# A change to a kernel

A Trainium2 kernel in Tile for eight cores. Each change is traced through the code before it is run; then its result is given, and at the end why.

## The inputs

From the reference program:

~~~python
kernel_name = 'mk_decoder_postln_d1_seqx_r4_8a495b'
~~~

The reference program's inputs, by name, type and shape, before any split over the cores:

~~~text
x: bfloat16 [4, 512, 256]
ctx_1024: bfloat16 [4, 1601, 256]
L0_attn_in_proj_w: bfloat16 [768, 256]
L0_attn_in_proj_b: bfloat16 [768]
L0_attn_out_proj_w: bfloat16 [256, 512]
L0_attn_out_proj_b: bfloat16 [256]
L0_attn_dyn_w: bfloat16 [240, 256]
L0_attn_dyn_b: bfloat16 [240]
L0_xattn_w_q: bfloat16 [256, 1024]
L0_xattn_w_kv: bfloat16 [256, 2048]
L0_xattn_w_out: bfloat16 [1024, 256]
L0_xattn_b_out: bfloat16 [256]
L0_ffn_Wg: bfloat16 [256, 8]
L0_ffn_W1: bfloat16 [8, 256, 512]
L0_ffn_b1: bfloat16 [8, 512]
L0_ffn_W2: bfloat16 [8, 512, 256]
L0_ffn_b2: bfloat16 [8, 256]
~~~

## The kernel

This version passes the check below.

~~~python
import concourse.bass as bass
import concourse.tile as tile
from concourse import mybir
from concourse.masks import make_identity
from concourse.kernels.custom_comms.mesh import tile_mesh_allgather_device
F32 = mybir.dt.float32
BF = mybir.dt.bfloat16
AF = mybir.ActivationFunctionType
ALU = mybir.AluOpType
AX = mybir.AxisListType
PSUM = bass.MemoryType.PSUM
EPS = 1e-5
NK = 1601
NKT = 13
GROUPS = [[0, 1], [2, 3]]
UNITS = [(0, 0), (0, 1), (1, 1), (1, 0)]
ALL = [list(range(8))]
def input_shard_spec():
    return {
        "x": (None, "hbm", None),
        "ctx_1024": (("core_a", "core_b"), None, None),
        "L0_xattn_w_q": (None, "hbm"),
    }
def kernel(tc, ins, outs):
    nc = tc.nc
    with (
        tc.tile_pool(name="const", bufs=1) as cp,
        tc.tile_pool(name="work", bufs=2) as wp,
        tc.tile_pool(name="pt", bufs=5) as pp,
        tc.tile_pool(name="psS", bufs=2, space=PSUM) as psS,
        tc.tile_pool(name="psO", bufs=1, space=PSUM) as psO,
        tc.tile_pool(name="psM", bufs=2, space=PSUM) as psM,
    ):
        with tc.manual_schedule(engines={mybir.EngineType.PE, mybir.EngineType.SP, mybir.EngineType.Pool}):
            body(tc, nc, ins, outs, cp, wp, pp, psS, psO, psM)
def body(tc, nc, ins, outs, cp, wp, pp, psS, psO, psM):
    out = outs[0]
    x = ins["x"]
    ctx = ins["ctx_1024"]
    act = nc.scalar.copy
    dve = nc.vector.tensor_copy
    ident = cp.tile([128, 128], BF, name="ident")
    make_identity(nc, ident[:])
    ones0 = cp.tile([128, 128], BF, name="ones0")
    nc.vector.memset(ones0[:], 0.0)
    nc.vector.memset(ones0[0:1, :], 1.0)
    brow = cp.tile([128, 1584], BF, name="brow")
    nc.vector.memset(brow[:], 0.0)
    epst = cp.tile([128, 1], F32, name="epst")
    nc.vector.memset(epst[:], EPS)
    xT = cp.tile([128, 2, 1024], BF, name="xT")
    xTo = cp.tile([128, 2, 256], BF, name="xTo")
    xo = cp.tile([128, 2, 256], BF, name="xo")
    wiT = cp.tile([128, 2, 768], BF, name="wiT")
    dyT = cp.tile([128, 2, 304], BF, name="dyT")
    woT = cp.tile([128, 4, 256], BF, name="woT")
    cT = cp.tile([128, 2, 1616], BF, name="cT")
    dysel = cp.tile([64, 256], BF, name="dysel")
    clast = cp.tile([1, 256], BF, name="clast")
    wo = cp.tile([128, 2, 512], BF, name="wo")
    wop = cp.tile([128, 2, 512], BF, name="wop")
    bvp = cp.tile([128, 2], BF, name="bvp")
    wkv = cp.tile([128, 2, 1024], BF, name="wkv")
    wq = cp.tile([128, 2, 512], BF, name="wq")
    wout = cp.tile([128, 8, 256], BF, name="wout")
    wg = cp.tile([128, 2, 8], BF, name="wg")
    w1 = cp.tile([128, 2, 8, 512], BF, name="w1")
    w2 = cp.tile([128, 4, 8, 256], BF, name="w2")
    b1n = cp.tile([32, 128], BF, name="b1n")
    b2 = cp.tile([128, 256], BF, name="b2")
    dw = ins["L0_attn_dyn_w"]
    db = ins["L0_attn_dyn_b"]
    bi = ins["L0_attn_in_proj_b"]
    p_act = nc.scalar.partition_id()
    t_act = p_act // 2
    h_act = p_act % 2
    h_sp = nc.sync.partition_id() % 2
    p_dve = nc.vector.partition_id()
    nc.sync.dma_start_transpose(xT[:], x[:, :, :].flatten_outer_dims())
    nc.scalar.dma_start(xo[:], x[bass.ds(t_act, 1), :, :].rearrange("o (q p) c -> p (o q) c", p=128))
    nc.sync.dma_start_transpose(wiT[:], ins["L0_attn_in_proj_w"][:, :])
    nc.scalar.dma_start(dysel[:], dw[:, :].rearrange("(h k) c -> h k c", k=15)[:, bass.ds(7 - t_act, 4), :])
    nc.scalar.dma_start(brow[0:1, 0:768], bi[:].unsqueeze(0))
    nc.scalar.dma_start(brow[0:1, 768:1008], db[:].unsqueeze(0))
    nc.scalar.dma_start(
        brow[0:1, 1008:1072].rearrange("p (h k) -> p h k", k=4),
        db[:].rearrange("(h k) -> h k", k=15)[:, bass.ds(7 - t_act, 4)].unsqueeze(0),
    )
    nc.sync.dma_start_transpose(dyT[:, :, 0:240], dw[:, :])
    nc.scalar.dma_start(bvp[:], bi[512:768].rearrange("(c p) -> p c", p=128))
    nc.sync.dma_start_transpose(cT[:, :, 0:1600], ctx[0, 0:1600, :])
    wkvv = ins["L0_xattn_w_kv"][:, :].rearrange("(k p) (a h c) -> p k a h c", p=128, a=2, h=2)
    for a in range(2):
        for k in range(2):
            nc.scalar.dma_start(wkv[:, k, a * 512 : (a + 1) * 512], wkvv[:, k, a, bass.ds(h_act, 1), :])
    nc.scalar.dma_start(wo[:], ins["L0_attn_out_proj_w"][:, :].rearrange("(a p) c -> p a c", p=128))
    nc.scalar.preload_act_table_set("natural_log_exp_and_others")
    nc.sync.dma_start(clast[:], ctx[0, 1600:1601, :])
    nc.sync.dma_start(brow[0:1, 1072:1328], ins["L0_attn_out_proj_b"][:].unsqueeze(0))
    nc.sync.dma_start(brow[0:1, 1328:1584], ins["L0_xattn_b_out"][:].unsqueeze(0))
    nc.sync.dma_start(wq[:], ins["L0_xattn_w_q"][:, :].rearrange("(k p) c -> p k c", p=128))
    woutv = ins["L0_xattn_w_out"][:, :].rearrange("(g k p) c -> p g k c", p=128, g=2)
    nc.sync.dma_start(wout[:, 0:4, :], woutv[:, bass.ds(h_sp, 1), :, :].rearrange("p g k c -> p (g k) c"))
    nc.sync.dma_start(wout[:, 4:8, :], woutv[:, bass.ds(1 - h_sp, 1), :, :].rearrange("p g k c -> p (g k) c"))
    for a in range(2):
        for g in range(2):
            nc.gpsimd.tensor_copy(
                wop[:, a, g * 256 : (g + 1) * 256].rearrange("p (d h) -> p d h", h=16),
                wo[:, a, g * 256 : (g + 1) * 256].rearrange("p (h d) -> p d h", d=16),
            )
    iota8 = cp.tile([128, 8], F32, name="iota8")
    nc.gpsimd.iota(iota8[:], pattern=[[1, 8]], base=0, channel_multiplier=0, allow_small_or_imprecise_dtypes=True)
    vaug = cp.tile([128, NKT, 8, 65], BF, name="vaug")
    nc.gpsimd.memset(vaug[:, 12], 0.0)
    nc.gpsimd.memset(vaug[:, :, :, 64:65], 1.0)
    PR = []
    for i in range(2):
        t = cp.tile([128, 512], BF, name=f"PR{i}")
        nc.gpsimd.memset(t[:], 0.0)
        PR.append(t)
    nc.gpsimd.memset(b2[:], 0.0)
    def ffn_loads():
        nc.sync.dma_start(wg[:], ins["L0_ffn_Wg"][:, :].rearrange("(k p) c -> p k c", p=128))
        nc.sync.dma_start(b1n[:], ins["L0_ffn_b1"][:, :].rearrange("e (k p) -> (e k) p", p=128))
        nc.sync.dma_start(b2[0:8, :], ins["L0_ffn_b2"][:, :])
        for e in range(0, 8, 2):
            for i in range(2):
                nc.sync.dma_start(w1[:, :, e + i, :], ins["L0_ffn_W1"][e + i].rearrange("(k p) h -> p k h", p=128))
            for i in range(2):
                nc.sync.dma_start(w2[:, :, e + i, :], ins["L0_ffn_W2"][e + i].rearrange("(k p) d -> p k d", p=128))
    ffn_loads()
    def transpose(o, i):
        nc.tensor.transpose(o, i, ident[0 : i.shape[0], 0 : i.shape[0]])
    def mtile():
        return psM.tile([128, 512], F32, name="m")
    def mtileb():
        return psM.tile([128, 1024], BF, name="m")
    mm = nc.tensor.matmul
    vTo = cp.tile([128, 2, 256], BF, name="vTo")
    bvf = cp.tile([128, 2], F32, name="bvf")
    lg = [cp.tile([128, 19, 16], F32, name=f"lg{q}") for q in range(2)]
    qd = [cp.tile([128, 16, 16], BF, name=f"qd{q}") for q in range(2)]
    kvd = [cp.tile([128, 4, 2, 16, 16], BF, name=f"kvd{q}") for q in range(2)]
    W = [cp.tile([128, 2, 4, 16], BF, name=f"W{q}") for q in range(2)]
    prods = {}
    x1 = [cp.tile([128, 256], F32, name=f"x1_{q}") for q in range(2)]
    x1T = {(q, o): cp.tile([128, 256], BF, name=f"x1T{q}{o}") for q in range(2) for o in range(2)}
    QT = {u: cp.tile([128, 4, 128], BF, name=f"QT{u[0]}{u[1]}") for u in UNITS}
    KT = cp.tile([128, 4, NK], BF, name="KT")
    On = {u: cp.tile([128, 520], BF, name=f"On{u[0]}{u[1]}") for u in UNITS}
    OT = [cp.tile([128, 8, 128], BF, name=f"OT{q}") for q in range(2)]
    rx = [cp.tile([128, 8, 256], BF, name=f"rx{q}") for q in range(2)]
    rO = [cp.tile([128, 8, 520], BF, name=f"rO{q}") for q in range(2)]
    rY = [cp.tile([128, 8, 256], BF, name=f"rY{q}") for q in range(2)]
    Op = [cp.tile([128, 520], BF, name=f"Op{q}") for q in range(2)]
    def exchange(dst, src):
        tile_mesh_allgather_device(tc, dst[:], src[:], "R p f -> S p R f", replica_groups=ALL)
    def x1_in(q):
        dve(x1T[q, 1][:], rx[q][:].rearrange("p (a b) f -> p a b f", b=2)[:, bass.ds(p_dve // 2, 1), bass.ds(1 - p_dve % 2, 1), :].rearrange("p a b f -> p (a b f)"))
    def O_in(q):
        dve(Op[q][:], rO[q][:].rearrange("p (a b) f -> p a b f", b=2)[:, bass.ds(p_dve // 2, 1), bass.ds(1 - p_dve % 2, 1), :].rearrange("p a b f -> p (a b f)"))
    def prep1():
        pst = mtileb()
        for k in range(2):
            for pt in range(2):
                transpose(pst[:, (k * 2 + pt) * 128 : (k * 2 + pt + 1) * 128], xo[:, pt, k * 128 : (k + 1) * 128])
        dve(xTo[:], pst[:, 0:512].rearrange("p (k c) -> p k c", k=2))
    def prep2():
        pst = mtileb()
        for k in range(2):
            transpose(pst[:, k * 64 : (k + 1) * 64], dysel[:, k * 128 : (k + 1) * 128])
        dve(dyT[:, :, 240:304], pst[:, 0:128].rearrange("p (k c) -> p k c", k=2))
        dve(bvf[:], bvp[:])
    def prep3():
        pst = mtileb()
        for c in range(4):
            for a in range(2):
                transpose(pst[:, c * 256 + a * 128 : c * 256 + (a + 1) * 128], wop[:, a, c * 128 : (c + 1) * 128])
        dve(woT[:], pst[:].rearrange("p (c e) -> p c e", c=4))
    def prep4():
        pst = mtileb()
        for k in range(2):
            transpose(pst[:, 2 * k : 2 * k + 1], clast[:, k * 128 : (k + 1) * 128])
        dve(cT[:, :, 1600:1601], pst[:, 0:4].rearrange("p (k c) -> p k c", k=2)[:, :, 0:1])
    def vproj_own():
        ps = mtile()
        for c in range(2):
            for k in range(2):
                mm(ps[:, c * 256 : (c + 1) * 256], wiT[:, k, 512 + c * 128 : 640 + c * 128], xTo[:, k, :], start=(c == 0 and k == 0), stop=(k == 1), skip_group_check=True)
        for c in range(2):
            nc.vector.tensor_scalar(vTo[:, c, :], ps[:, c * 256 : (c + 1) * 256], bvf[:, c : c + 1], None, op0=ALU.add)
    def a_q(q, eng):
        ps = mtile()
        for k in range(2):
            mm(ps[:, 0:256], xTo[:, k, q * 128 : (q + 1) * 128], wiT[:, k, 0:256], start=(k == 0), stop=False)
        mm(ps[:, 0:256], ones0[:], brow[:, 0:256], start=False, stop=True)
        eng(qd[q][:].rearrange("p d h -> p h d"), ps[:, 0:256].rearrange("p (h d) -> p h d", d=16))
    def a_kv(q, s, eng):
        ps = mtile()
        mm(ps[:, 256:512], ones0[:], brow[:, 512:768], start=True, stop=False, skip_group_check=True)
        for k in range(2):
            mm(ps[:], xT[:, k, s * 256 + q * 128 : s * 256 + (q + 1) * 128], wiT[:, k, 256:768], start=False, stop=(k == 1), skip_group_check=True)
        eng(kvd[q][:, s].rearrange("p a d h -> p a h d"), ps[:].rearrange("p (a h d) -> p a h d", a=2, d=16))
    def a_lg(q, eng):
        ps = mtile()
        for k in range(2):
            mm(ps[:, 0:304], vTo[:, k, q * 128 : (q + 1) * 128], dyT[:, k, :], start=(k == 0), stop=False)
        mm(ps[:, 0:304], ones0[:], brow[:, 768:1072], start=False, stop=True)
        eng(lg[q][:, 0:15, :].rearrange("p k h -> p h k"), ps[:, 0:240].rearrange("p (h k) -> p h k", k=15))
        eng(lg[q][:, 15:19, :].rearrange("p k h -> p h k"), ps[:, 240:304].rearrange("p (h k) -> p h k", k=4))
    def a_conv_softmax(q):
        l = lg[q]
        mx = wp.tile([128, 16], F32, name="mx")
        nc.vector.tensor_reduce(mx[:], l[:, 0:15, :].rearrange("p k h -> p h k"), axis=AX.X, op=ALU.max)
        nc.vector.tensor_sub(l[:], l[:], mx[:].unsqueeze(1).to_broadcast([128, 19, 16]))
        nc.scalar.activation(l[:], l[:], AF.Exp)
        zc = wp.tile([128, 16], F32, name="zc")
        nc.vector.tensor_reduce(zc[:], l[:, 0:15, :].rearrange("p k h -> p h k"), axis=AX.X, op=ALU.add)
        nc.vector.reciprocal(zc[:], zc[:])
        nc.vector.tensor_mul(W[q][:, 1], l[:, 15:19, :], zc[:].unsqueeze(1).to_broadcast([128, 4, 16]))
    def a_attn(q):
        prod = wp.tile([128, 4, 256], BF, name="prod")
        sc = wp.tile([128, 4, 16], F32, name="sc")
        nc.vector.tensor_mul(
            prod[:],
            kvd[q][:, :, 0].rearrange("p s d h -> p s (d h)"),
            qd[q][:].rearrange("p d h -> p (d h)").unsqueeze(1).to_broadcast([128, 4, 256]),
        )
        nc.vector.tensor_reduce(sc[:], prod[:].rearrange("p s (d h) -> p s h d", h=16), axis=AX.X, op=ALU.add)
        ma = wp.tile([128, 16], F32, name="ma")
        nc.vector.tensor_reduce(ma[:], sc[:].rearrange("p s h -> p h s"), axis=AX.X, op=ALU.max)
        nc.vector.tensor_sub(sc[:], sc[:], ma[:].unsqueeze(1).to_broadcast([128, 4, 16]))
        nc.scalar.activation(sc[:], sc[:], AF.Exp, scale=0.25)
        za = wp.tile([128, 16], F32, name="za")
        nc.vector.tensor_reduce(za[:], sc[:].rearrange("p s h -> p h s"), axis=AX.X, op=ALU.add)
        nc.vector.reciprocal(za[:], za[:])
        nc.vector.tensor_mul(W[q][:, 0], sc[:], za[:].unsqueeze(1).to_broadcast([128, 4, 16]))
    def a_prod(q, g):
        prod = wp.tile([128, 4, 16, 16], BF, name=f"prod2_{g}")
        nc.vector.tensor_mul(prod[:], kvd[q][:, :, 1], W[q][:, g].unsqueeze(2).to_broadcast([128, 4, 16, 16]))
        prods[q, g] = prod
    catT = [cp.tile([128, 4, 128], BF, name=f"catT{q}") for q in range(2)]
    def a_sum(q, g, eng):
        ps = mtile()
        prod = prods[q, g]
        for c in range(2):
            for s in range(4):
                mm(
                    ps[:, c * 128 : (c + 1) * 128],
                    prod[:, s, c * 8 : (c + 1) * 8, :].rearrange("p d h -> p (d h)"),
                    ident[:],
                    start=(c == 0 and s == 0), stop=(s == 3), skip_group_check=True,
                )
        eng(catT[q][:, g * 2 : g * 2 + 2, :], ps[:, 0:256].rearrange("p (c t) -> p c t", c=2))
    def layernorm(y, outs_):
        st = wp.tile([128, 6], F32, name="st")
        mv = wp.tile([128, 2], F32, name="mv")
        rs = wp.tile([128, 1], F32, name="rs")
        nc.vector.bn_stats(st[:], y)
        nc.vector.bn_aggr(mv[:], st[:])
        nc.scalar.activation(rs[:], mv[:, 1:2], AF.Ln, bias=epst[:])
        nc.scalar.activation(rs[:], rs[:], AF.Exp, scale=-0.5)
        for o in outs_:
            nc.vector.tensor_scalar(o, y, mv[:, 0:1], rs[:], op0=ALU.subtract, op1=ALU.mult)
    def a_out(q):
        ps = mtile()
        for c in range(4):
            mm(ps[:, 0:256], catT[q][:, c, :], woT[:, c, :], start=(c == 0), stop=False)
        mm(ps[:, 0:256], ones0[:], brow[:, 1072:1328], start=False, stop=True)
        y = wp.tile([128, 256], F32, name="y1")
        xb = wp.tile([128, 256], BF, name="x1b")
        nc.vector.tensor_add(y[:], ps[:, 0:256], xo[:, q])
        layernorm(y[:], [xb[:], x1[q][:]])
        return xb
    def to_T(dst, src):
        pst = mtileb()
        for k in range(2):
            transpose(pst[:, k * 128 : (k + 1) * 128], src[:, k * 128 : (k + 1) * 128])
        dve(dst, pst[:, 0:256])
    def qproj(u):
        ps = mtile()
        for i in range(4):
            for k in range(2):
                mm(ps[:, i * 128 : (i + 1) * 128], wq[:, k, i * 128 : (i + 1) * 128], x1T[u][:, k * 128 : (k + 1) * 128], start=(i == 0 and k == 0), stop=(k == 1), skip_group_check=True)
        dve(QT[u][:], ps[:].rearrange("p (h t) -> p h t", h=4))
    def kproj(hp, b, eng):
        ps = psS.tile([128, 2, 512], F32, name="s")
        n = 0
        for j in range(2):
            c0 = b * 1024 + j * 512
            m = min(512, NK - c0)
            n += m
            for k in range(2):
                mm(ps[:, j, 0:m], wkv[:, k, hp * 128 : (hp + 1) * 128], cT[:, k, c0 : c0 + m], start=(k == 0), stop=(k == 1))
        eng(KT[:, hp, b * 1024 : b * 1024 + n], ps[:].rearrange("p j c -> p (j c)")[:, 0:n])
    def vproj(b, eng):
        ps = psS.tile([128, 2, 512], F32, name="s")
        kts = [kt for kt in (2 * b, 2 * b + 1) if kt < NKT]
        n = min(128, NK - kts[0] * 128)
        for j, kt in enumerate(kts):
            for k in range(2):
                mm(ps[0:n, j, :], cT[:, k, kt * 128 : kt * 128 + n], wkv[:, k, 512:1024], start=(k == 0), stop=(k == 1))
        m = len(kts)
        eng(vaug[0:n, kts[0] : kts[0] + m, :, 0:64], ps[0:n, 0:m, :].rearrange("p j (h d) -> p j h d", d=64))
    chunks = []
    for u in UNITS:
        for gi, grp in enumerate(GROUPS):
            for hi, hp in enumerate(grp):
                for b in range(3):
                    chunks.append((u, gi, [(hp, hi, kt) for kt in range(4 * b, 4 * b + 4)], hi == 0 and b == 0, False))
            chunks.append((u, gi, [(hp, hi, 12) for hi, hp in enumerate(grp)], False, True))
    ptile = {}
    oacc = {}
    def S(g):
        u, gi, items, first, rem = chunks[g]
        n = 65 if rem else 128
        ps = psS.tile([128, 2, 512], F32, name="s")
        for i, (hp, hi, kt) in enumerate(items):
            for j in range(2):
                mm(ps[0:n, j, i * 128 : (i + 1) * 128], KT[64 * j : 64 * j + 64, hp, kt * 128 : kt * 128 + n], QT[u][64 * j : 64 * j + 64, hp, :], start=True, stop=True)
        w = 128 * len(items)
        P = PR[gi][:].rearrange("p (j w) -> p j w", j=2) if rem else pp.tile([128, 2, 512], BF, name="P")
        nc.scalar.activation(P[0:n, :, 0:w], ps[0:n, :, 0:w], AF.Exp, scale=0.125)
        ptile[g] = P
    def AV(g):
        u, gi, items, first, rem = chunks[g]
        if first:
            oacc[u, gi] = [psO.tile([128, 4, 65], F32, name=f"o{r}") for r in range(2)]
        ot = oacc[u, gi]
        P = ptile[g]
        for i, (hp, hi, kt) in enumerate(items):
            for j in range(2):
                for r in range(2):
                    mm(
                        ot[r][:, hi * 2 + j, :],
                        P[64 * r : 64 * r + 64, j, i * 128 : (i + 1) * 128],
                        vaug[64 * r : 64 * r + 64, kt, hp * 2 + j, :],
                        start=(first and i == 0 and j == 0), stop=rem, skip_group_check=True,
                    )
        if rem:
            osb = wp.tile([128, 4, 65], F32, name="osb")
            rl = wp.tile([128, 4, 1], F32, name="rl")
            dve(osb[:], ot[0][:])
            nc.vector.tensor_add(osb[:], ot[1][:], osb[:])
            nc.vector.reciprocal(rl[:], osb[:, :, 64:65])
            nc.vector.tensor_mul(
                On[u][:, gi * 256 : (gi + 1) * 256].rearrange("p (h d) -> p h d", d=64),
                osb[:, :, 0:64],
                rl[:].to_broadcast([128, 4, 64]),
            )
            dve(On[u][:, 512 + gi * 4 : 516 + gi * 4], osb[:, :, 64])
    def oT(q, own):
        src = On[q, 0] if own else Op[q]
        pst = mtileb()
        for i in range(4):
            transpose(pst[:, i * 128 : (i + 1) * 128], src[:, i * 128 : (i + 1) * 128])
        o = 0 if own else 4
        dve(OT[q][:, o : o + 4, :], pst[:, 0:512].rearrange("p (h t) -> p h t", t=128))
    b1T = cp.tile([128, 32], F32, name="b1T")
    x2T = [cp.tile([128, 256], BF, name=f"x2T{q}") for q in range(2)]
    x2 = [cp.tile([128, 256], F32, name=f"x2_{q}") for q in range(2)]
    score = [cp.tile([128, 8], F32, name=f"score{q}") for q in range(2)]
    scb = [cp.tile([128, 128], BF, name=f"scb{q}") for q in range(2)]
    acc = [cp.tile([128, 256], F32, name=f"acc{q}") for q in range(2)]
    yo = [cp.tile([128, 256], BF, name=f"yo{q}") for q in range(2)]
    for q in range(2):
        nc.gpsimd.memset(scb[q][:], 0.0)
    hTs = {}
    x2bs = {}
    def f_b1():
        pst = mtileb()
        transpose(pst[:, 0:32], b1n[:])
        dve(b1T[:], pst[:, 0:32])
    def f_out(q):
        ps = mtile()
        for hp in range(8):
            mm(ps[:, 0:256], OT[q][:, hp, :], wout[:, hp, :], start=(hp == 0), stop=False)
        mm(ps[:, 0:256], ones0[:], brow[:, 1328:1584], start=False, stop=True)
        y = wp.tile([128, 256], F32, name="y2")
        xb = wp.tile([128, 256], BF, name="x2b")
        nc.vector.tensor_add(y[:], ps[:, 0:256], x1[q][:])
        layernorm(y[:], [xb[:], x2[q][:]])
        x2bs[q] = xb
    def f_gate(q):
        ps = mtile()
        for k in range(2):
            mm(ps[:, 0:8], x2T[q][:, k * 128 : (k + 1) * 128], wg[:, k, :], start=(k == 0), stop=(k == 1))
        gl = wp.tile([128, 8], F32, name="gl")
        dve(gl[:], ps[:, 0:8])
        m8 = wp.tile([128, 8], F32, name="m8")
        ix = wp.tile([128, 8], mybir.dt.uint32, name="ix")
        nc.vector.max(m8[:], gl[:])
        nc.vector.max_index(ix[:], m8[:], gl[:])
        ixf = wp.tile([128, 2], F32, name="ixf")
        dve(ixf[:], ix[:, 0:2])
        dd = wp.tile([128, 2], F32, name="dd")
        nc.vector.tensor_sub(dd[:, 1:2], m8[:, 1:2], m8[:, 0:1])
        nc.scalar.activation(dd[:, 1:2], dd[:, 1:2], AF.Exp)
        nc.vector.tensor_scalar(dd[:, 0:1], dd[:, 1:2], 1.0, None, op0=ALU.add)
        nc.vector.reciprocal(dd[:, 0:1], dd[:, 0:1])
        nc.vector.tensor_mul(dd[:, 1:2], dd[:, 1:2], dd[:, 0:1])
        s1 = wp.tile([128, 2, 8], F32, name="s1")
        for i in range(2):
            nc.vector.tensor_scalar(s1[:, i], iota8[:], ixf[:, i : i + 1], dd[:, i : i + 1], op0=ALU.is_equal, op1=ALU.mult)
        nc.vector.tensor_add(score[q][:], s1[:, 0], s1[:, 1])
        dve(scb[q][:, 0:8], score[q][:])
    def f_b2(q):
        pst = mtileb()
        transpose(pst[:, 0:128], scb[q][:])
        scT = wp.tile([128, 128], BF, name="scT")
        dve(scT[:], pst[:, 0:128])
        ps = mtile()
        mm(ps[:, 0:256], scT[:], b2[:], start=True, stop=True)
        nc.vector.tensor_add(acc[q][:], ps[:, 0:256], x2[q][:])
    def f_h(q, e, alloc, nact):
        ps = alloc()
        for m in range(4):
            for k in range(2):
                mm(ps[:, m * 128 : (m + 1) * 128], w1[:, k, e, m * 128 : (m + 1) * 128], x2T[q][:, k * 128 : (k + 1) * 128], start=(m == 0 and k == 0), stop=(k == 1), skip_group_check=True)
        hT = wp.tile([128, 4, 128], BF, name="hT")
        for m in range(4):
            b = b1T[:, e * 4 + m : e * 4 + m + 1]
            if m < nact:
                nc.scalar.activation(hT[:, m, :], ps[:, m * 128 : (m + 1) * 128], AF.Relu, bias=b)
            else:
                nc.vector.tensor_scalar(hT[:, m, :], ps[:, m * 128 : (m + 1) * 128], b, 0.0, op0=ALU.add, op1=ALU.max)
        hTs[q, e] = hT
    def f_y(q, e, alloc):
        ps = alloc()
        hT = hTs[q, e]
        for m in range(4):
            mm(ps[:, 0:256], hT[:, m, :], w2[:, m, e, :], start=(m == 0), stop=(m == 3))
        nc.vector.scalar_tensor_tensor(acc[q][:], ps[:, 0:256], score[q][:, e : e + 1], acc[q][:], op0=ALU.mult, op1=ALU.add)
    def f_fin(q):
        layernorm(acc[q][:], [yo[q][:]])
    ov = out[:, :, :].rearrange("t (h q p) c -> p (t h) q c", h=2, p=128)
    def finish(q):
        f_fin(q)
        exchange(rY[q], yo[q])
        nc.sync.dma_start(ov[:, 0:4, q, :], rY[q][:, 0:4, :])
        nc.scalar.dma_start(ov[:, 4:8, q, :], rY[q][:, 4:8, :])
    prep1()
    prep2()
    vproj_own()
    a_lg(0, act)
    a_q(0, act)
    for s in range(4):
        a_kv(0, s, act)
    a_conv_softmax(0)
    a_attn(0)
    a_prod(0, 1)
    prep4()
    for hp in range(4):
        for b in range(2):
            kproj(hp, b, act)
    prep3()
    a_prod(0, 0)
    a_sum(0, 1, act)
    for b in range(3):
        vproj(b, act)
    a_sum(0, 0, act)
    xb = a_out(0)
    for b in range(3, 7):
        vproj(b, act)
    to_T(x1T[0, 0][:], xb)
    exchange(rx[0], x1T[0, 0])
    qproj((0, 0))
    fill = {}
    def at(g, fn, *a):
        fill.setdefault(g, []).append((fn, a))
    state = {}
    at(0, a_lg, 1, dve)
    at(0, a_q, 1, dve)
    for s in range(4):
        at(2 + 2 * (s // 2), a_kv, 1, s, dve)
    at(4, a_conv_softmax, 1)
    at(4, a_attn, 1)
    at(5, a_prod, 1, 1)
    at(5, a_prod, 1, 0)
    at(6, x1_in, 0)
    at(8, qproj, (0, 1))
    at(12, a_sum, 1, 1, dve)
    at(12, a_sum, 1, 0, dve)
    at(14, lambda: state.__setitem__("xb", a_out(1)))
    at(17, lambda: to_T(x1T[1, 0][:], state["xb"]))
    at(18, exchange, rx[1], x1T[1, 0])
    at(18, qproj, (1, 0))
    at(22, x1_in, 1)
    at(24, qproj, (1, 1))
    at(19, oT, 0, True)
    at(30, exchange, rO[0], On[0, 1])
    at(34, f_b1)
    at(35, O_in, 0)
    at(36, oT, 0, False)
    at(37, f_out, 0)
    at(40, lambda: to_T(x2T[0][:], x2bs[0]))
    at(41, f_gate, 0)
    at(43, f_b2, 0)
    at(44, exchange, rO[1], On[1, 1])
    for e in range(8):
        at(41 + 2 * (e // 1), f_h, 0, e, mtile, 0)
        at(43 + 2 * (e // 1), f_y, 0, e, mtile)
    at(48, O_in, 1)
    at(50, oT, 1, False)
    at(58, finish, 0)
    NCH = len(chunks)
    S(0)
    S(1)
    for g in range(NCH):
        if g + 2 < NCH:
            S(g + 2)
        for fn, a in fill.pop(g, []):
            fn(*a)
        if g >= 1:
            AV(g - 1)
    AV(NCH - 1)
    for g in sorted(fill):
        for fn, a in fill[g]:
            fn(*a)
    oT(1, True)
    f_out(1)
    to_T(x2T[1][:], x2bs[1])
    f_gate(1)
    def stile():
        return psS.tile([128, 512], F32, name="s")
    f_h(1, 0, stile, 2)
    f_h(1, 1, stile, 2)
    f_b2(1)
    for e in range(8):
        f_y(1, e, mtile)
        if e + 2 < 8:
            f_h(1, e + 2, stile, 2)
    finish(1)
~~~

## The check

Each version is built for the chip and then run in the instruction-level simulator with its race detector on. The run must end, and the outputs must be finite and agree with the reference within bounds. A version can fail by a data race, a semaphore race, a deadlock, NaN or inf, wrong values, a read of memory that it has not written, or a refusal by the build. The simulator fills memory that was never written with NaN and refuses most reads of bytes that still belong to an earlier tile. Tile gives a tile its slot at its first write; tiles of one tag take their slots in the order in which the code first writes them, while other ready work may be reordered; a deadlock over slots is found when the kernel is built. The race detector takes semaphore waits and drains, with what follows from them, as order. Queue order serves between TensorE's matmuls and transposes, except in the row-tile case below; on another engine it does not order a compute instruction's write after an earlier compute instruction's read, whatever the distance. It also counts as data races, when nothing orders them, two engines on one PSUM bank and 32-partition quadrant, reads included; two matmuls from different row tiles of one tiling mode into one bank and quadrant; and two Pool instructions in which different Q7 cores both read or both write the same 16 partitions, the cores being counted from each operand's start partition. A wait on an engine's compute instruction covers its earlier compute instructions. Most reads of SBUF or PSUM bytes last written under another tensor's name are refused, padding included.

## Change 1, to the kernel above

~~~diff
--- before.py
+++ after.py
@@ -27,13 +27,14 @@
         tc.tile_pool(name="const", bufs=1) as cp,
         tc.tile_pool(name="work", bufs=2) as wp,
         tc.tile_pool(name="pt", bufs=5) as pp,
+        tc.tile_pool(name="ht", bufs=4) as hp_,
         tc.tile_pool(name="psS", bufs=2, space=PSUM) as psS,
         tc.tile_pool(name="psO", bufs=1, space=PSUM) as psO,
         tc.tile_pool(name="psM", bufs=2, space=PSUM) as psM,
     ):
         with tc.manual_schedule(engines={mybir.EngineType.PE, mybir.EngineType.SP, mybir.EngineType.Pool}):
-            body(tc, nc, ins, outs, cp, wp, pp, psS, psO, psM)
-def body(tc, nc, ins, outs, cp, wp, pp, psS, psO, psM):
+            body(tc, nc, ins, outs, cp, wp, pp, hp_, psS, psO, psM)
+def body(tc, nc, ins, outs, cp, wp, pp, hp_, psS, psO, psM):
     out = outs[0]
     x = ins["x"]
     ctx = ins["ctx_1024"]
@@ -44,6 +45,8 @@
     ones0 = cp.tile([128, 128], BF, name="ones0")
     nc.vector.memset(ones0[:], 0.0)
     nc.vector.memset(ones0[0:1, :], 1.0)
+    wsrc = cp.tile([128, 512], BF, name="wsrc")
+    nc.vector.memset(wsrc[:], 0.0)
     brow = cp.tile([128, 1584], BF, name="brow")
     nc.vector.memset(brow[:], 0.0)
     epst = cp.tile([128, 1], F32, name="epst")
@@ -74,11 +77,10 @@
     p_act = nc.scalar.partition_id()
     t_act = p_act // 2
     h_act = p_act % 2
-    h_sp = nc.sync.partition_id() % 2
     p_dve = nc.vector.partition_id()
-    nc.sync.dma_start_transpose(xT[:], x[:, :, :].flatten_outer_dims())
     nc.scalar.dma_start(xo[:], x[bass.ds(t_act, 1), :, :].rearrange("o (q p) c -> p (o q) c", p=128))
     nc.sync.dma_start_transpose(wiT[:], ins["L0_attn_in_proj_w"][:, :])
+    nc.sync.dma_start_transpose(xT[:], x[:, :, :].flatten_outer_dims())
     nc.scalar.dma_start(dysel[:], dw[:, :].rearrange("(h k) c -> h k c", k=15)[:, bass.ds(7 - t_act, 4), :])
     nc.scalar.dma_start(brow[0:1, 0:768], bi[:].unsqueeze(0))
     nc.scalar.dma_start(brow[0:1, 768:1008], db[:].unsqueeze(0))
@@ -99,6 +101,7 @@
     nc.sync.dma_start(brow[0:1, 1072:1328], ins["L0_attn_out_proj_b"][:].unsqueeze(0))
     nc.sync.dma_start(brow[0:1, 1328:1584], ins["L0_xattn_b_out"][:].unsqueeze(0))
     nc.sync.dma_start(wq[:], ins["L0_xattn_w_q"][:, :].rearrange("(k p) c -> p k c", p=128))
+    h_sp = nc.sync.partition_id() % 2
     woutv = ins["L0_xattn_w_out"][:, :].rearrange("(g k p) c -> p g k c", p=128, g=2)
     nc.sync.dma_start(wout[:, 0:4, :], woutv[:, bass.ds(h_sp, 1), :, :].rearrange("p g k c -> p (g k) c"))
     nc.sync.dma_start(wout[:, 4:8, :], woutv[:, bass.ds(1 - h_sp, 1), :, :].rearrange("p g k c -> p (g k) c"))
@@ -136,6 +139,10 @@
     def mtileb():
         return psM.tile([128, 1024], BF, name="m")
     mm = nc.tensor.matmul
+    def warm(n, w=512):
+        ps = mtile()
+        for i in range(n):
+            mm(ps[:, 0:w], ones0[:], wsrc[:, 0:w], start=True, stop=True)
     vTo = cp.tile([128, 2, 256], BF, name="vTo")
     bvf = cp.tile([128, 2], F32, name="bvf")
     lg = [cp.tile([128, 19, 16], F32, name=f"lg{q}") for q in range(2)]
@@ -293,6 +300,12 @@
             for k in range(2):
                 mm(ps[:, j, 0:m], wkv[:, k, hp * 128 : (hp + 1) * 128], cT[:, k, c0 : c0 + m], start=(k == 0), stop=(k == 1))
         eng(KT[:, hp, b * 1024 : b * 1024 + n], ps[:].rearrange("p j c -> p (j c)")[:, 0:n])
+    def kproj1(hp, c0):
+        n = min(512, NK - c0)
+        ps = mtile()
+        for k in range(2):
+            mm(ps[:, 0:n], wkv[:, k, hp * 128 : (hp + 1) * 128], cT[:, k, c0 : c0 + n], start=(k == 0), stop=(k == 1))
+        dve(KT[:, hp, c0 : c0 + n], ps[:, 0:n])
     def vproj(b, eng):
         ps = psS.tile([128, 2, 512], F32, name="s")
         kts = [kt for kt in (2 * b, 2 * b + 1) if kt < NKT]
@@ -349,13 +362,15 @@
                 rl[:].to_broadcast([128, 4, 64]),
             )
             dve(On[u][:, 512 + gi * 4 : 516 + gi * 4], osb[:, :, 64])
-    def oT(q, own):
+    def oT(q, own, gs=(0, 1)):
         src = On[q, 0] if own else Op[q]
         pst = mtileb()
-        for i in range(4):
-            transpose(pst[:, i * 128 : (i + 1) * 128], src[:, i * 128 : (i + 1) * 128])
-        o = 0 if own else 4
-        dve(OT[q][:, o : o + 4, :], pst[:, 0:512].rearrange("p (h t) -> p h t", t=128))
+        n = 256 * len(gs)
+        b = gs[0] * 256
+        for i in range(n // 128):
+            transpose(pst[:, i * 128 : (i + 1) * 128], src[:, b + i * 128 : b + (i + 1) * 128])
+        o = (0 if own else 4) + 2 * gs[0]
+        dve(OT[q][:, o : o + n // 128, :], pst[:, 0:n].rearrange("p (h t) -> p h t", t=128))
     b1T = cp.tile([128, 32], F32, name="b1T")
     x2T = [cp.tile([128, 256], BF, name=f"x2T{q}") for q in range(2)]
     x2 = [cp.tile([128, 256], F32, name=f"x2_{q}") for q in range(2)]
@@ -371,14 +386,20 @@
         pst = mtileb()
         transpose(pst[:, 0:32], b1n[:])
         dve(b1T[:], pst[:, 0:32])
-    def f_out(q):
-        ps = mtile()
-        for hp in range(8):
-            mm(ps[:, 0:256], OT[q][:, hp, :], wout[:, hp, :], start=(hp == 0), stop=False)
+    y2p = [cp.tile([128, 256], F32, name=f"y2p{q}") for q in range(2)]
+    def f_out_a(q, slots):
+        ps = mtile()
+        for i, hp in enumerate(slots):
+            mm(ps[:, 0:256], OT[q][:, hp, :], wout[:, hp, :], start=(i == 0), stop=False)
         mm(ps[:, 0:256], ones0[:], brow[:, 1328:1584], start=False, stop=True)
+        nc.vector.tensor_add(y2p[q][:], ps[:, 0:256], x1[q][:])
+    def f_out_b(q, slots):
+        ps = mtile()
+        for i, hp in enumerate(slots):
+            mm(ps[:, 0:256], OT[q][:, hp, :], wout[:, hp, :], start=(i == 0), stop=(i == len(slots) - 1))
         y = wp.tile([128, 256], F32, name="y2")
         xb = wp.tile([128, 256], BF, name="x2b")
-        nc.vector.tensor_add(y[:], ps[:, 0:256], x1[q][:])
+        nc.vector.tensor_add(y[:], ps[:, 0:256], y2p[q][:])
         layernorm(y[:], [xb[:], x2[q][:]])
         x2bs[q] = xb
     def f_gate(q):
@@ -411,13 +432,13 @@
         dve(scT[:], pst[:, 0:128])
         ps = mtile()
         mm(ps[:, 0:256], scT[:], b2[:], start=True, stop=True)
-        nc.vector.tensor_add(acc[q][:], ps[:, 0:256], x2[q][:])
+        nc.vector.tensor_add(acc[q][:], ps[:, 0:256], acc[q][:])
     def f_h(q, e, alloc, nact):
         ps = alloc()
         for m in range(4):
             for k in range(2):
                 mm(ps[:, m * 128 : (m + 1) * 128], w1[:, k, e, m * 128 : (m + 1) * 128], x2T[q][:, k * 128 : (k + 1) * 128], start=(m == 0 and k == 0), stop=(k == 1), skip_group_check=True)
-        hT = wp.tile([128, 4, 128], BF, name="hT")
+        hT = hp_.tile([128, 4, 128], BF, name="hT")
         for m in range(4):
             b = b1T[:, e * 4 + m : e * 4 + m + 1]
             if m < nact:
@@ -430,7 +451,7 @@
         hT = hTs[q, e]
         for m in range(4):
             mm(ps[:, 0:256], hT[:, m, :], w2[:, m, e, :], start=(m == 0), stop=(m == 3))
-        nc.vector.scalar_tensor_tensor(acc[q][:], ps[:, 0:256], score[q][:, e : e + 1], acc[q][:], op0=ALU.mult, op1=ALU.add)
+        nc.vector.scalar_tensor_tensor(acc[q][:], ps[:, 0:256], score[q][:, e : e + 1], (x2 if e == 0 else acc)[q][:], op0=ALU.mult, op1=ALU.add)
     def f_fin(q):
         layernorm(acc[q][:], [yo[q][:]])
     ov = out[:, :, :].rearrange("t (h q p) c -> p (t h) q c", h=2, p=128)
@@ -438,7 +459,8 @@
         f_fin(q)
         exchange(rY[q], yo[q])
         nc.sync.dma_start(ov[:, 0:4, q, :], rY[q][:, 0:4, :])
-        nc.scalar.dma_start(ov[:, 4:8, q, :], rY[q][:, 4:8, :])
+        nc.sync.dma_start(ov[:, 4:8, q, :], rY[q][:, 4:8, :])
+    warm(14)
     prep1()
     prep2()
     vproj_own()
@@ -448,22 +470,26 @@
         a_kv(0, s, act)
     a_conv_softmax(0)
     a_attn(0)
+    a_prod(0, 0)
     a_prod(0, 1)
     prep4()
-    for hp in range(4):
-        for b in range(2):
-            kproj(hp, b, act)
+    kproj(0, 0, act)
+    vproj(0, act)
+    kproj(0, 1, dve)
+    vproj(1, act)
     prep3()
-    a_prod(0, 0)
+    vproj(2, act)
+    vproj(3, act)
+    a_sum(0, 0, act)
     a_sum(0, 1, act)
-    for b in range(3):
-        vproj(b, act)
-    a_sum(0, 0, act)
-    xb = a_out(0)
-    for b in range(3, 7):
-        vproj(b, act)
-    to_T(x1T[0, 0][:], xb)
+    vproj(4, act)
+    a_out_xb = a_out(0)
+    vproj(5, act)
+    kproj(1, 0, act)
+    vproj(6, act)
+    to_T(x1T[0, 0][:], a_out_xb)
     exchange(rx[0], x1T[0, 0])
+    kproj(1, 1, act)
     qproj((0, 0))
     fill = {}
     def at(g, fn, *a):
@@ -472,37 +498,42 @@
     at(0, a_lg, 1, dve)
     at(0, a_q, 1, dve)
     for s in range(4):
-        at(2 + 2 * (s // 2), a_kv, 1, s, dve)
+        at((1, 2, 3, 4)[s], a_kv, 1, s, dve)
+    for i, c0 in enumerate(range(0, NK, 512)):
+        at((2, 2, 4, 4)[i], kproj1, 2, c0)
+        at((6, 6, 7, 7)[i], kproj1, 3, c0)
     at(4, a_conv_softmax, 1)
     at(4, a_attn, 1)
     at(5, a_prod, 1, 1)
     at(5, a_prod, 1, 0)
-    at(6, x1_in, 0)
-    at(8, qproj, (0, 1))
-    at(12, a_sum, 1, 1, dve)
-    at(12, a_sum, 1, 0, dve)
-    at(14, lambda: state.__setitem__("xb", a_out(1)))
-    at(17, lambda: to_T(x1T[1, 0][:], state["xb"]))
+    at(8, x1_in, 0)
+    at(9, qproj, (0, 1))
+    at(13, a_sum, 1, 1, dve)
+    at(13, a_sum, 1, 0, dve)
+    at(15, lambda: state.__setitem__("xb", a_out(1)))
+    at(18, lambda: to_T(x1T[1, 0][:], state["xb"]))
     at(18, exchange, rx[1], x1T[1, 0])
-    at(18, qproj, (1, 0))
-    at(22, x1_in, 1)
-    at(24, qproj, (1, 1))
-    at(19, oT, 0, True)
-    at(30, exchange, rO[0], On[0, 1])
-    at(34, f_b1)
+    at(21, oT, 0, True)
+    at(21, qproj, (1, 0))
+    at(24, x1_in, 1)
+    at(25, qproj, (1, 1))
+    at(26, f_out_a, 0, (0, 1, 2, 3))
+    at(26, f_b1)
+    at(29, exchange, rO[0], On[0, 1])
     at(35, O_in, 0)
     at(36, oT, 0, False)
-    at(37, f_out, 0)
-    at(40, lambda: to_T(x2T[0][:], x2bs[0]))
-    at(41, f_gate, 0)
-    at(43, f_b2, 0)
-    at(44, exchange, rO[1], On[1, 1])
+    at(38, f_out_b, 0, (4, 5, 6, 7))
+    at(42, lambda: to_T(x2T[0][:], x2bs[0]))
+    at(43, f_gate, 0)
+    at(43, exchange, rO[1], On[1, 1])
     for e in range(8):
-        at(41 + 2 * (e // 1), f_h, 0, e, mtile, 0)
-        at(43 + 2 * (e // 1), f_y, 0, e, mtile)
-    at(48, O_in, 1)
+        at(43 + 2 * e, f_h, 0, e, mtile, 0)
+        at(47 + 2 * e, f_y, 0, e, mtile)
+    at(50, f_b2, 0)
+    at(49, O_in, 1)
     at(50, oT, 1, False)
-    at(58, finish, 0)
+    at(51, oT, 1, True, (0,))
+    at(53, f_out_a, 1, (4, 5, 6, 7, 0, 1))
     NCH = len(chunks)
     S(0)
     S(1)
@@ -515,19 +546,27 @@
             AV(g - 1)
     AV(NCH - 1)
     for g in sorted(fill):
-        for fn, a in fill[g]:
+        for fn, a in fill.pop(g):
             fn(*a)
-    oT(1, True)
-    f_out(1)
+    oT(1, True, (1,))
+    f_out_b(1, (2, 3))
+    finish(0)
+    warm(7)
     to_T(x2T[1][:], x2bs[1])
+    hbuf = {}
+    def halloc(e):
+        def f():
+            if e % 2 == 0:
+                hbuf[e // 2] = psS.tile([128, 2, 512], F32, name="s")
+            return hbuf[e // 2][:, e % 2, :]
+        return f
     f_gate(1)
-    def stile():
-        return psS.tile([128, 512], F32, name="s")
-    f_h(1, 0, stile, 2)
-    f_h(1, 1, stile, 2)
-    f_b2(1)
+    for e in range(3):
+        f_h(1, e, halloc(e), 4 if e < 2 else 3)
     for e in range(8):
         f_y(1, e, mtile)
-        if e + 2 < 8:
-            f_h(1, e + 2, stile, 2)
+        if e + 3 < 8:
+            f_h(1, e + 3, halloc(e + 3), 3)
+        if e == 3:
+            f_b2(1)
     finish(1)
~~~

### Trace

1. The diff in order, without judgement.
- New SBUF pool `ht`, bufs=4, passed to `body` as `hp_`.
- New const tile `wsrc` [128,512] BF, memset by DVE.
- The `xT` transpose moves behind `wiT`; `h_sp` moves down to just above `woutv`.
- `warm(n)`: matmuls of `ones0` and `wsrc` into a psM tile of tag `m`.
- `kproj1`: one psM tile, evacuated by DVE into `KT`.
- `oT` gains `gs`, selecting half of the heads.
- `f_out` splits into `f_out_a` and `f_out_b`, with const tiles `y2p0` and `y2p1` [128,256] F32.
- `f_b2` adds into `acc`; `f_y` with e==0 starts from `x2`; `hT` moves from `wp` (2 slots) to `ht` (4 slots).
- Both output stores of `finish` go on SP.
- The prologue, the `at` schedule and the tail are reordered; the tail uses `halloc` with [128,2,512] tiles of tag `s`.

2. Warm matmuls. `mm(ps[:, 0:w], ones0[:], wsrc[:, 0:w], start=True, stop=True)` writes one 2 KiB bank. `wsrc` and `ones0` are memset in full by earlier DVE code. No reader exists, and the next tile of tag `m` is written by the same PE queue. Nothing reads garbage, since `prep1` overwrites what it later reads.

3. Moved `h_sp`: its first use is `woutv[:, bass.ds(h_sp, 1), ...]`, one line below the new place. The two transposes stay on SP, one stream.

4. Does every `KT` column exist before `S` reads it? Chunks 0-6 use heads 0 and 1, and 7-13 use 2 and 3. `kproj` for heads 0 and 1 is called with b=0 and 1 before `S(0)`. `range(0, 1601, 512)` gives 0, 512, 1024, 1536 with n = 512, 512, 512, 65. Head 2 is written at g=2, 2, 4, 4; `S(7)` is issued at g=5 and `S(9)` at g=7. Head 3 is written at 6, 6, 7, 7; `S(10)` comes at g=8 and the remainder `S(13)` at g=11. Column 1600 of `cT` comes from `prep4()`, ahead of `kproj(0, 1, dve)`. Closed.

5. Attention schedule. `a_kv(1, 3)` lands at g=4 ahead of `a_attn(1)`, because it is appended first. `qproj((0, 1))` at 9 precedes `S(14)` at 12; `qproj((1, 1))` at 25 precedes `S(28)` at 26; `qproj((1, 0))` at 21 precedes `S(42)` at 40. `x1T[1,0]` is written at 18 ahead of the exchange at 18, in append order. `vproj(0..6)` all precede the first `AV`.

6. Output projection. `On[0,0]` is finished by `AV(13)` at g=14, and `oT` runs at 21. `On[0,1]` ends at g=28, with the exchange at 29; `On[1,1]` ends at g=42, with the exchange at 43. `On[1,0]` group 0 ends with `AV(48)` at g=49, and `oT(1, True, (0,))` runs at 51. `f_out_a(1)` at 53 reads slots 4-7 (written at 50) and 0, 1 (at 51). `oT(1, True, (1,))` fills 2 and 3: b=256, n=256, o=2. `f_out_b` has `stop` on its last matmul. Slots add to eight for each q, with the bias once.

7. FFN. At g=47 `f_y(0,0)` is appended before `f_h(0,2)`, so two to three `hT` slots are live out of four. `acc` is first written by e=0 as score·y + `x2`; `f_b2(0)` at 50 follows e=0 at 47 and only adds. For q=1 `f_b2` follows e=3. The last `f_y(0,7)` sits at 61; NCH=56, so the leftover loop runs it before `finish(0)`. In the tail three `hT` are live at a time, and `f_h(1,3)` takes the fourth slot. `halloc` gives each e its own bank of the pair, and `start` on m=0, k=0 clears that bank only.

8. PSUM space: psS 2×2 banks, psO 2, psM 2, eight in all, as many as the Trainium skill gives per partition. Nothing grows.

9. SBUF space: does the new pool fit? Growth is `wsrc` 1024, `y2p` 2×1024, and `hT` from 2×1024 to 4×1024, which is 5120 B per partition. The base is large, so a byte sum follows. Const tiles:
- w1, w2: 32768; rO 16640; vaug 13520; KT 12808. Running 75736.
- kvd, rx, rY at 8192 each: 100312. cT 6464: 106776.
- xT, wkv, wout, QT, OT at 4096 each: 127256. On 4160: 131416.
- brow 3168, wiT 3072, lg 2432, Op 2080: 142168.
- woT, wo, wop, wq, PR, x1, x1T, catT, x2, acc at 2048 each: 162648.
- xTo, xo, vTo, qd, x2T, yo at 1024 each: 168792. dyT 1216: 170008.
- dysel, clast, b2, W, scb at 512 each: 172568. ident, ones0, b1n: 173336.
- b1T, iota8, wg, score, epst, bvp, bvf: 173608.

10. `wp` without `hT`, per slot: prod, prod2_0, prod2_1 6144; y1, y2 2048; x1b, x2b 1024; osb 1040; sc, scT 512; mx, zc, ma, za, s1 320; st, mv, rs, rl, gl, m8, ix, ixf, dd 164. That is 11252, twice 22504. `P` is 2048×5 = 10240.
Before: 173608 + 22504 + 10240 + 2048 = 208400. After: 213520, without any padding. All pools are open together, so nothing is reused between them.

11. The limit: the Trainium skill gives 224 KiB active less 16 KiB of DMA-descriptor scratch, about 208 KiB, which is 212992 B. The old total fits with 4592 B left; the new one passes it by 528 B. Rounding tiles to 32 B raises it: KT +24, vaug +16, On +64, Op +32, osb +32, and the small tiles +328, for 214016 B, 1024 B over. The one softness is the "about" in the limit. The shapes leave no tile to drop from the sum, because each name is its own tag.

12. Weighing. Orders, slots, banks and arithmetic of the reordered schedule close in steps 2 to 8. The fault found is space: with `wsrc`, `y2p` and four `hT` slots the pools ask for about 209 KiB where 208 are usable. It would be met at build time, before any instruction runs. The forecast is a refusal by the build; a pass remains possible only if the usable size is a little larger than stated.

Verdict before the run: the build refuses it (chance of passing: 24 in 100).

### Result

The version was refused by the build.

~~~text
ValueError: Not enough space for pool "ht" with 4 kb per partition, max_allocated=0 in MemoryType.SB. There was 2.84375 kb per partition left
Pool allocated at kernel.py:35
~~~

## Trying a fix

Steps 9 to 11 found this fault. The message gives pool "ht" 4 kb, the four `hT` slots of 1024 B, with 2.84375 kb (2912 B) left: 1184 B short, against step 11's 1024 B. `y2p` takes 2048 B, yet `acc[q]`, of the same shape, is idle until `f_y(q, 0)`, so it can hold the partial sum.

~~~diff
--- before.py
+++ after.py
@@ -387,5 +387,4 @@
         transpose(pst[:, 0:32], b1n[:])
         dve(b1T[:], pst[:, 0:32])
-    y2p = [cp.tile([128, 256], F32, name=f"y2p{q}") for q in range(2)]
     def f_out_a(q, slots):
         ps = mtile()
@@ -393,5 +392,5 @@
             mm(ps[:, 0:256], OT[q][:, hp, :], wout[:, hp, :], start=(i == 0), stop=False)
         mm(ps[:, 0:256], ones0[:], brow[:, 1328:1584], start=False, stop=True)
-        nc.vector.tensor_add(y2p[q][:], ps[:, 0:256], x1[q][:])
+        nc.vector.tensor_add(acc[q][:], ps[:, 0:256], x1[q][:])
     def f_out_b(q, slots):
         ps = mtile()
@@ -400,5 +399,5 @@
         y = wp.tile([128, 256], F32, name="y2")
         xb = wp.tile([128, 256], BF, name="x2b")
-        nc.vector.tensor_add(y[:], ps[:, 0:256], y2p[q][:])
+        nc.vector.tensor_add(y[:], ps[:, 0:256], acc[q][:])
         layernorm(y[:], [xb[:], x2[q][:]])
         x2bs[q] = xb
~~~

Dropping `y2p` frees 2048 B, so `ht` finds 4960 B for its 4096 and 864 B remain. `f_out_b(q)` reads `acc[q]` before `f_y(q, 0)` overwrites it from `x2`, and Tile orders that write after the read. `f_b2` still adds after e=0. The risk left is a fault hidden by the early refusal, such as a race or a slot cycle in the new schedule; the printed order shows none. Chance of passing: 83 in 100.

The patched version passed the check.

The run confirms that the pools now fit and that the reordered schedule passes the check; the patched version was not run on a chip. The patch cures the shortage. It adds no order that matters: `f_y(q, 0)` already needs `x2[q]`, which comes from the sum that `f_out_b` forms out of `acc[q]`. It gives up only the separate buffer and keeps the change, the four `hT` slots included. The 864 B margin is recounted, not printed by the run.

## Why change 1 failed

The rule that decides the case comes from the message: the pools open together must fit the partition, and a pool gets only what the earlier ones leave. The Trainium skill's page "SBUF — State Buffer" gives about 208 KiB usable.

What protected these lines before the change was slack. The change grows the pools by 5120 B net: 1024 for `wsrc`, 2048 for the `y2p` tiles, and 2048 for `hT`, which leaves two slots in `work` for four in `ht`. Without that growth 3936 B were spare.

On a chip. The build refuses this version, so no program exists and nothing reaches a chip.

The trace in hindsight. Right outcome, by the right cause: steps 9 to 11 decided it, by adding the pools in bytes. The tile sums recount correctly: 173608, 22504, 10240, 2048 for the old `hT`, 5120 of growth and 496 B of rounding, giving 214016.

Three margins are false. Step 11: "The old total fits with 4592 B left" and "the new one passes it by 528 B" leave out the rounding; by the message 3936 B were left and 1184 B were missing. Step 11: "for 214016 B, 1024 B over" should be 1184 B over. All three are measured against 212992 B, while the rounded sum and the message together give 212832 B; the source of the 160 B between is not printed. Step 3 has a slip without effect: the first use of `h_sp` is two lines below its new place, since the line that defines `woutv` stands between. Step 7 has another: "two to three `hT` slots are live out of four" is one too many for q=0. At g=47 `f_y(0,0)` comes before `f_h(0,2)` in the fixed order of PE, and each later pair follows the same order, so at most two are live.

The result settles the doubt about the "about" in the limit. The closings in steps 2 to 8 could not be tested while the build refused the version; the patched version, with the same schedule, passed and bears them out as far as the check reaches.

To carry over. When a change adds const tiles or a new pool to a kernel already within a few KiB of the SBUF limit, add up every pool per partition in bytes, tiles rounded up, including extra `bufs` and what leaves the old pool.
